# Finer input loads and waits at the start of a hand-synchronised AdaLN feed-forward kernel, a regrouped setup, and a split final output tile

A Trainium2 kernel in raw Bass, reviewed for correctness before it was run.

## The reference

~~~python
import numpy as np
import jax
import jax.numpy as jnp
def _softmax(x, axis=-1):
    return jax.nn.softmax(x, axis=axis)
def _gelu(x):
    return jax.nn.gelu(x, approximate=True)
def _silu(x):
    return jax.nn.silu(x)
def _sigmoid(x):
    return jax.nn.sigmoid(x)
def _layernorm(x, axis=-1, eps=1e-05):
    m = jnp.mean(x, axis=axis, keepdims=True)
    v = jnp.var(x, axis=axis, keepdims=True)
    return (x - m) / jnp.sqrt(v + eps)
def _scatter_add(tgt, idx, src, axis=0):
    return tgt.at[idx].add(src)
def _segment_sum(src, seg, n):
    return jax.ops.segment_sum(src, seg, n)
kernel_name = 'mk_adaln_ffn_d1_seqx_r4_780567'
def setup_inputs(seed: int=0):
    np.random.seed(seed)
    _w = jnp.asarray
    def _rec_inputs():
        import jax
        import jax.numpy as jnp
        _rk = jax.random.key(seed)
        x = -0.000125 + 0.9999 * jax.random.normal(jax.random.fold_in(_rk, 1), (16, 256, 256), jnp.float32)
        _lenS = 256 - jax.random.randint(jax.random.fold_in(_rk, 7), (16,), 0, max(1, 256 // 4) + 1, jnp.int32)
        _lenS2 = 256 - jax.random.randint(jax.random.fold_in(_rk, 8), (16,), 0, max(1, 256 // 4) + 1, jnp.int32)
        cond_1024 = 0.00513981 + 1.0024 * jax.random.normal(jax.random.fold_in(_rk, 11), (16, 256), jnp.float32)
        return (x, cond_1024)
    x, cond_1024 = _rec_inputs()
    def _L0_cond_setup():
        import jax, jax.numpy as jnp
        import numpy as np
        IN_FEATURES = 256
        OUT_FEATURES = 256
        BATCH = 32
        SEQ = 256
        EPS = 1e-08
        key = jax.random.key(seed)
        k1, k2, k3 = jax.random.split(key, 3)
        Efou = jax.random.normal(k1, (BATCH, SEQ, IN_FEATURES), dtype=jnp.float32)
        y = jax.random.normal(k2, (BATCH, IN_FEATURES), dtype=jnp.float32)
        weight = jax.random.normal(k3, (IN_FEATURES, OUT_FEATURES), dtype=jnp.float32)
        return {'Efou': Efou, 'y': y, 'weight': weight}
    _L0_cond_all = _L0_cond_setup()
    _L0_cond_in = {k: v for k, v in _L0_cond_all.items() if k in ('weight',)}
    del _L0_cond_all
    def _L0_ffn_setup():
        import jax, jax.numpy as jnp
        import numpy as np
        import math
        D_IN = 256
        FEATURES = (1024, 1024, 256)
        BATCH, SEQ = (8, 512)
        def _conn_dense(kernel_bool, x):
            w = jnp.where(kernel_bool, jnp.float32(1.0), jnp.float32(-1.0))
            return x @ w
        key = jax.random.key(seed)
        kx, kk0, kk1, kk2 = jax.random.split(key, 4)
        x = jax.random.normal(kx, (BATCH, SEQ, D_IN), dtype=jnp.float32)
        k0 = jax.random.randint(kk0, (2 * D_IN, FEATURES[0]), 0, 2).astype(jnp.bool_)
        k1 = jax.random.randint(kk1, (FEATURES[0], FEATURES[1]), 0, 2).astype(jnp.bool_)
        k2 = jax.random.randint(kk2, (FEATURES[1], FEATURES[2]), 0, 2).astype(jnp.bool_)
        s0 = jnp.asarray(1.0 / math.sqrt(2 * D_IN), dtype=jnp.float32)
        s1 = jnp.asarray(1.0 / math.sqrt(FEATURES[0]), dtype=jnp.float32)
        s2 = jnp.asarray(1.0 / math.sqrt(FEATURES[1]), dtype=jnp.float32)
        return {'x': x, 'k0': k0, 'k1': k1, 'k2': k2, 's0': s0, 's1': s1, 's2': s2}
    _L0_ffn_all = _L0_ffn_setup()
    _L0_ffn_in = {k: v for k, v in _L0_ffn_all.items() if k in ('k0', 'k1', 'k2', 's0', 's1', 's2')}
    del _L0_ffn_all
    return {'x': x, 'cond_1024': cond_1024, 'L0_cond_weight': _L0_cond_in['weight'], 'L0_ffn_k0': _L0_ffn_in['k0'], 'L0_ffn_k1': _L0_ffn_in['k1'], 'L0_ffn_k2': _L0_ffn_in['k2'], 'L0_ffn_s0': _L0_ffn_in['s0'], 'L0_ffn_s1': _L0_ffn_in['s1'], 'L0_ffn_s2': _L0_ffn_in['s2']}
def reference(x, cond_1024, L0_cond_weight, L0_ffn_k0, L0_ffn_k1, L0_ffn_k2, L0_ffn_s0, L0_ffn_s1, L0_ffn_s2):
    import jax
    import jax.numpy as jnp
    def _L0_cond_ref(Efou, y, weight):
        import jax, jax.numpy as jnp
        import numpy as np
        IN_FEATURES = 256
        OUT_FEATURES = 256
        BATCH = 32
        SEQ = 256
        EPS = 1e-08
        scale = 1.0 / np.sqrt(np.float32(weight.shape[0]))
        ys = y * scale
        d = jax.lax.rsqrt(jnp.einsum('bi,io->bo', ys * ys, weight * weight) + EPS)
        out = jnp.einsum('bsi,io->bso', Efou * ys[:, None, :], weight) * d[:, None, :]
        return out
    def _L0_ffn_ref(x, k0, k1, k2, s0, s1, s2):
        import jax, jax.numpy as jnp
        import numpy as np
        import math
        D_IN = 256
        FEATURES = (1024, 1024, 256)
        BATCH, SEQ = (8, 512)
        def _conn_dense(kernel_bool, x):
            w = jnp.where(kernel_bool, jnp.float32(1.0), jnp.float32(-1.0))
            return x @ w
        h = jnp.concatenate([x, -x], axis=-1)
        h = s0 * _conn_dense(k0, h)
        h = jax.nn.relu(h) * 2
        h = s1 * _conn_dense(k1, h)
        h = jax.nn.relu(h) * 2
        h = s2 * _conn_dense(k2, h)
        return h
    x = x + _L0_ffn_ref(_L0_cond_ref(x, cond_1024, L0_cond_weight), L0_ffn_k0, L0_ffn_k1, L0_ffn_k2, L0_ffn_s0, L0_ffn_s1, L0_ffn_s2)
    return x
_drawn_inputs = setup_inputs
def setup_inputs(seed=0):
    import zlib
    import numpy as np
    out = dict(_drawn_inputs(seed))
    spreads = {}
    factors = {}
    for name, (base, spread) in spreads.items():
        noise = np.random.default_rng([zlib.crc32(name.encode()), seed]).standard_normal(out[name].shape)
        drawn = base * np.exp(spread * noise) if base else spread * noise
        out[name] = jnp.asarray(drawn.astype(out[name].dtype))
    for name, factor in factors.items():
        out[name] = (out[name] * factor).astype(out[name].dtype)
    return out
~~~

## The kernel before

This version passed the check below.

~~~python
import concourse.bass as bass
from concourse import mybir
from contextlib import ExitStack
P = 128
BATCH, SEQ, D = 16, 256, 256
HID = 1024
EPS = 1e-8
ROWS = 512
CHUNKS = BATCH * SEQ // ROWS
PER = ROWS // SEQ
KD, KH = D // P, HID // P
WAKE = 6
RING = 4
WIDE = 2 * KH
def build(nc, x, cond, w, k0, k1, k2, s, out):
    fp32, fp32r, u8 = mybir.dt.float32, mybir.dt.float32r, mybir.dt.uint8
    ALU = mybir.AluOpType
    ACT = mybir.ActivationFunctionType
    ctx = ExitStack()
    with ctx:
        def sb(name, shape, dt=fp32):
            return ctx.enter_context(nc.sbuf_tensor(name, shape, dt))
        def banks(name, n):
            return [ctx.enter_context(nc.psum_tensor(f"{name}{i}", [P, ROWS], fp32)) for i in range(n)]
        def sem(name):
            return ctx.enter_context(nc.semaphore(name))
        x_sb = sb("x_sb", [P, CHUNKS, KD, ROWS])
        cond_sb = sb("cond_sb", [P, KD, BATCH])
        w_sb = sb("w_sb", [P, KD, D])
        s_sb = sb("s_sb", [P, 3])
        k0_sb = sb("k0_sb", [P, KH, 2, KD, P], u8)
        k1_sb = sb("k1_sb", [P, KH, KH, P], u8)
        k2_sb = sb("k2_sb", [P, KH, D], u8)
        ys = sb("ys", [P, KD, BATCH])
        ys2 = sb("ys2", [P, KD, BATCH])
        w2_sb = sb("w2_sb", [P, KD, D])
        var = sb("var", [P, KD, BATCH])
        root = sb("root", [P, KD, BATCH])
        rough = sb("rough", [P, KD, BATCH])
        step_a = sb("step_a", [P, KD, BATCH])
        step_b = sb("step_b", [P, KD, BATCH])
        demod = sb("demod", [P, KD, BATCH])
        idle = sb("idle", [P, ROWS], mybir.dt.bfloat16)
        gain = sb("gain", [P, 2])
        wt0 = sb("wt0", [P, KH, KD, P], fp32r)
        wt1 = sb("wt1", [P, KH, KH, P], fp32r)
        wt2 = sb("wt2", [P, KH, D], fp32r)
        xs = sb("xs", [P, 2, KD, ROWS])
        h0 = [sb(f"h0_{part}", [P, KD, ROWS], fp32r) for part in ("hi", "lo")]
        h1 = [sb(f"h1_{part}", [P, KH, ROWS], fp32r) for part in ("hi", "lo")]
        h2 = [sb(f"h2_{part}", [P, KH, ROWS], fp32r) for part in ("hi", "lo")]
        t_cond = sb("t_cond", [P, KD, ROWS])
        t_wide = sb("t_wide", [P, RING, ROWS])
        wide_ps = banks("wide_ps", RING)
        cond_ps = banks("cond_ps", KD)
        out_ps = banks("out_ps", KD)
        cond_in, w_in, s_in = sem("cond_in"), sem("w_in"), sem("s_in")
        x_in = [sem(f"x_in{c}") for c in range(CHUNKS)]
        k0_in, k1_in, k2_in = [sem("k0_in0"), sem("k0_in1")], [sem("k1_in0"), sem("k1_in1")], sem("k2_in")
        idle_made, root_table = sem("idle_made"), sem("root_table")
        ys_made, setup_v = sem("ys_made"), sem("setup_v")
        squares_made = sem("squares_made")
        var_summed, var_made, root_made, demod_made = (
            sem("var_summed"), sem("var_made"), sem("root_made"), sem("demod_made"))
        gain_made = sem("gain_made")
        wt0_made, wt1_made, wt2_made = sem("wt0_made"), sem("wt1_made"), sem("wt2_made")
        xs_made = sem("xs_made")
        cond_done = sem("cond_done")
        cond_scaled = sem("cond_scaled")
        cond_split = sem("cond_split")
        wide_done = sem("wide_done")
        wide_relu = sem("wide_relu")
        wide_split = sem("wide_split")
        hi_made = sem("hi_made")
        out_done = sem("out_done")
        y_made = sem("y_made")
        y_stored = sem("y_stored")
        block = ctx.enter_context(nc.Block())
        @block.sync
        def _(sp):
            sp.dma_start(w_sb[:], w).then_inc(w_in, 16)
            sp.dma_start(x_sb[:, 0], x[:, 0]).then_inc(x_in[0], 16)
            sp.dma_start(x_sb[:, 1], x[:, 1]).then_inc(x_in[1], 16)
            half = KH // 2
            for i in range(2):
                sp.dma_start(k0_sb[:, i * half:(i + 1) * half], k0[:, i * half:(i + 1) * half]).then_inc(k0_in[i], 16)
            for i in range(2):
                sp.dma_start(k1_sb[:, i * half:(i + 1) * half], k1[:, i * half:(i + 1) * half]).then_inc(k1_in[i], 16)
            sp.dma_start(k2_sb[:], k2).then_inc(k2_in, 16)
            for c in range(2, CHUNKS):
                sp.dma_start(x_sb[:, c], x[:, c]).then_inc(x_in[c], 16)
            def store(c):
                for m in range(KD):
                    sp.wait_ge(y_made, KD * c + m + 1)
                    sp.dma_start(out[:, c, m], x_sb[:, c, m]).then_inc(y_stored, 16)
            with sp.Fori(0, CHUNKS) as c:
                store(c)
            sp.wait_ge(y_stored, 16 * KD * CHUNKS)
        @block.gpsimd
        def _(pool):
            for m in range(KH):
                if m % (KH // 2) == 0:
                    pool.wait_ge(k1_in[m // (KH // 2)], 16)
                pool.tensor_scalar(wt1[:, m], k1_sb[:, m], 2.0, -1.0, ALU.mult, ALU.add).then_inc(wt1_made, 1)
            pool.wait_ge(k2_in, 16)
            pool.tensor_scalar(wt2[:], k2_sb[:], 2.0, -1.0, ALU.mult, ALU.add).then_inc(wt2_made, 1)
        @block.scalar
        def _(act):
            act.dma_start(cond_sb[:], cond).then_inc(cond_in, 16)
            act.dma_start(s_sb[:], s.to_broadcast([P, 3])).then_inc(s_in, 16)
            def modulate(c, slot=0):
                for kt in range(KD):
                    for b in range(PER):
                        last = act.activation(xs[:, slot, kt, b * SEQ:(b + 1) * SEQ], x_sb[:, c, kt, b * SEQ:(b + 1) * SEQ],
                                              ACT.Copy, scale=ys[:, kt, bass.ds(PER * c + b, 1)])
                last.then_inc(xs_made, 1)
            def scale_cond(c, first=False):
                for m in range(KD):
                    act.wait_ge(cond_done, KD * c + m + 1)
                    if not first:
                        act.wait_ge(cond_split, KD * (c - 1) + m + 1)
                    for b in range(PER):
                        last = act.activation(t_cond[:, m, b * SEQ:(b + 1) * SEQ], cond_ps[m][:, b * SEQ:(b + 1) * SEQ],
                                              ACT.Copy, scale=demod[:, m, bass.ds(PER * c + b, 1)])
                    last.then_inc(cond_scaled, 1)
            def relu(c, layer, first=False):
                for m in range(KH):
                    n = WIDE * c + KH * layer + m
                    act.wait_ge(wide_done, n + 1)
                    if not (first and m < RING):
                        act.wait_ge(wide_split, n - RING + 1)
                    act.activation(t_wide[:, m % RING], wide_ps[m % RING][:], ACT.Relu,
                                   scale=gain[:, layer:layer + 1]).then_inc(wide_relu, 1)
            act.wait_ge(idle_made, 1)
            act.activation(root[:, 0, 0:1], idle[:, 0:1], ACT.Sqrt).then_inc(root_table, 1)
            act.wait_ge(var_made, 1)
            act.wait_ge(root_table, 1)
            act.activation(root[:], var[:], ACT.Sqrt).then_inc(root_made, 1)
            act.wait_ge(ys_made, 1)
            act.wait_ge(x_in[1], 16)
            modulate(1, slot=1)
            act.wait_ge(demod_made, 1)
            scale_cond(0, first=True)
            act.wait_ge(gain_made, 1)
            relu(0, 0, first=True)
            scale_cond(1)
            for c in range(2, CHUNKS):
                act.wait_ge(x_in[c], 16)
            modulate(2)
            relu(0, 1)
            with act.Fori(1, CHUNKS - 2) as c:
                relu(c, 0)
                scale_cond(c + 1)
                modulate(c + 2)
                relu(c, 1)
            relu(CHUNKS - 2, 0)
            scale_cond(CHUNKS - 1)
            relu(CHUNKS - 2, 1)
            relu(CHUNKS - 1, 0)
            relu(CHUNKS - 1, 1)
        @block.vector
        def _(dve):
            def split(t, h, slot, ready, count):
                dve.tensor_copy(h[0][:, slot], t).then_inc(hi_made, 1)
                dve.wait_ge(hi_made, count)
                dve.tensor_tensor(h[1][:, slot], t, h[0][:, slot].bitcast(fp32), ALU.subtract).then_inc(ready, 1)
            def before(c):
                return (WIDE + KD) * c + KD
            def split_cond(c, at):
                for m in range(KD):
                    dve.wait_ge(cond_scaled, KD * c + m + 1)
                    split(t_cond[:, m], h0, m, cond_split, at + m + 1)
            def split_wide(c, layer, at):
                for m in range(KH):
                    dve.wait_ge(wide_relu, WIDE * c + KH * layer + m + 1)
                    split(t_wide[:, m % RING], (h1, h2)[layer], m, wide_split, at + m + 1)
            def finish(c):
                for m in range(KD):
                    dve.wait_ge(out_done, KD * c + m + 1)
                    dve.scalar_tensor_tensor(x_sb[:, c, m], out_ps[m][:], s_sb[:, 2:3], x_sb[:, c, m],
                                             ALU.mult, ALU.add).then_inc(y_made, 1)
            def fold(m):
                if m % (KH // 2) == 0:
                    dve.wait_ge(k0_in[m // (KH // 2)], 16)
                dve.tensor_tensor(wt0[:, m], k0_sb[:, m, 0], k0_sb[:, m, 1], ALU.subtract).then_inc(wt0_made, 1)
            dve.memset(idle[:], 0.0).then_inc(idle_made, 1)
            dve.wait_ge(cond_in, 16)
            dve.tensor_scalar(ys[:], cond_sb[:], float(D) ** -0.5, None, ALU.mult).then_inc(ys_made, 1)
            dve.wait_ge(ys_made, 1)
            dve.tensor_tensor(ys2[:], ys[:], ys[:], ALU.mult).then_inc(squares_made, 1)
            dve.wait_ge(w_in, 16)
            dve.tensor_tensor(w2_sb[:], w_sb[:], w_sb[:], ALU.mult).then_inc(squares_made, 1)
            dve.wait_ge(x_in[0], 16)
            for kt in range(KD):
                for b in range(PER):
                    last = dve.tensor_scalar(xs[:, 0, kt, b * SEQ:(b + 1) * SEQ], x_sb[:, 0, kt, b * SEQ:(b + 1) * SEQ],
                                             ys[:, kt, b:b + 1], None, ALU.mult)
            last.then_inc(xs_made, 1)
            dve.wait_ge(s_in, 16)
            dve.tensor_scalar(gain[:, 0:1], s_sb[:, 0:1], 4.0, None, ALU.mult).then_inc(gain_made, 1)
            dve.tensor_scalar(gain[:, 1:2], s_sb[:, 1:2], 2.0, None, ALU.mult).then_inc(setup_v, 1)
            dve.wait_ge(var_summed, 1)
            for m in range(KD):
                last = dve.tensor_scalar(var[:, m], out_ps[m][:, 0:BATCH], EPS, None, ALU.add)
            last.then_inc(var_made, 1)
            dve.wait_ge(root_made, 1)
            dve.reciprocal(rough[:], root[:]).then_inc(setup_v, 1)
            dve.wait_ge(setup_v, 2)
            dve.scalar_tensor_tensor(step_a[:], rough[:], -0.5, var[:], ALU.mult, ALU.mult).then_inc(setup_v, 1)
            dve.wait_ge(setup_v, 3)
            dve.tensor_tensor(step_b[:], step_a[:], rough[:], ALU.mult).then_inc(setup_v, 1)
            dve.wait_ge(setup_v, 4)
            dve.scalar_tensor_tensor(demod[:], step_b[:], 1.5, rough[:], ALU.add, ALU.mult).then_inc(demod_made, 1)
            fold(0)
            fold(1)
            split_cond(0, 0)
            for m in range(2, KH):
                fold(m)
            split_wide(0, 0, before(0))
            split_cond(1, before(0) + KH)
            split_wide(0, 1, before(0) + KH + KD)
            with dve.Fori(1, CHUNKS - 1) as c:
                split_wide(c, 0, before(c))
                split_cond(c + 1, before(c) + KH)
                finish(c - 1)
                split_wide(c, 1, before(c) + KH + KD)
            c = CHUNKS - 1
            split_wide(c, 0, before(c))
            finish(c - 1)
            split_wide(c, 1, before(c) + KH)
            finish(c)
        @block.tensor
        def _(pe):
            def project(c, first=False, slot=0):
                pe.wait_ge(xs_made, c + 1)
                for m in range(KD):
                    if not first:
                        pe.wait_ge(cond_scaled, KD * (c - 1) + m + 1)
                    for kt in range(KD):
                        mm = pe.matmul(cond_ps[m][:], w_sb[:, kt, m * P:(m + 1) * P], xs[:, slot, kt],
                                       start=(kt == 0), stop=(kt == KD - 1))
                    mm.then_inc(cond_done, 1)
            def layer1(c, first=False):
                for m in range(KH):
                    n = WIDE * c + m
                    if first:
                        pe.wait_ge(wt0_made, m + 1)
                    if not (first and m < RING):
                        pe.wait_ge(wide_relu, n - RING + 1)
                    for kt in range(KD):
                        if m == 0:
                            pe.wait_ge(cond_split, KD * c + kt + 1)
                        for part in range(2):
                            mm = pe.matmul(wide_ps[m % RING][:], wt0[:, m, kt], h0[part][:, kt],
                                           start=(kt == 0 and part == 0), stop=(kt == KD - 1 and part == 1))
                    mm.then_inc(wide_done, 1)
            def layer2(c, first=False):
                for m in range(KH):
                    n = WIDE * c + KH + m
                    if first:
                        pe.wait_ge(wt1_made, m + 1)
                    pe.wait_ge(wide_relu, n - RING + 1)
                    for kt in range(KH):
                        if m == 0:
                            pe.wait_ge(wide_split, WIDE * c + kt + 1)
                        for part in range(2):
                            mm = pe.matmul(wide_ps[m % RING][:], wt1[:, m, kt], h1[part][:, kt],
                                           start=(kt == 0 and part == 0), stop=(kt == KH - 1 and part == 1))
                    mm.then_inc(wide_done, 1)
            def layer3(c, first=False):
                if first:
                    pe.wait_ge(wt2_made, 1)
                else:
                    pe.wait_ge(y_made, KD * c)
                for m in range(KD):
                    for kt in range(KH):
                        if m == 0:
                            pe.wait_ge(wide_split, WIDE * c + KH + kt + 1)
                        for part in range(2):
                            mm = pe.matmul(out_ps[m][:], wt2[:, kt, m * P:(m + 1) * P], h2[part][:, kt],
                                           start=(kt == 0 and part == 0), stop=(kt == KH - 1 and part == 1))
                    mm.then_inc(out_done, 1)
            pe.wait_ge(idle_made, 1)
            for i in range(WAKE):
                pe.matmul(out_ps[0][:], idle[:, 0:P], idle[:], start=True, stop=True)
            pe.wait_ge(squares_made, 2)
            for m in range(KD):
                for kt in range(KD):
                    mm = pe.matmul(out_ps[m][:, 0:BATCH], w2_sb[:, kt, m * P:(m + 1) * P], ys2[:, kt],
                                   start=(kt == 0), stop=(kt == KD - 1))
            mm.then_inc(var_summed, 1)
            project(0, first=True)
            project(1, slot=1)
            layer1(0, first=True)
            layer2(0, first=True)
            layer1(1)
            project(2)
            layer3(0, first=True)
            layer2(1)
            with pe.Fori(2, CHUNKS - 1) as c:
                layer1(c)
                project(c + 1)
                layer3(c - 1)
                layer2(c)
            layer1(CHUNKS - 1)
            layer3(CHUNKS - 2)
            layer2(CHUNKS - 1)
            layer3(CHUNKS - 1)
def kernel(x, cond_1024, L0_cond_weight, L0_ffn_k0, L0_ffn_k1, L0_ffn_k2, L0_ffn_s0, L0_ffn_s1, L0_ffn_s2):
    import numpy as np
    import concourse.bacc as bacc
    from concourse.bass_utils import run_bass_kernel_spmd
    arrays = {
        "x": np.asarray(x).reshape(CHUNKS, ROWS, KD, P).transpose(3, 0, 2, 1),
        "cond": np.asarray(cond_1024).reshape(BATCH, KD, P).transpose(2, 1, 0),
        "w": np.asarray(L0_cond_weight).reshape(KD, P, D).transpose(1, 0, 2),
        "k0": np.asarray(L0_ffn_k0).reshape(2, KD, P, KH, P).transpose(2, 3, 0, 1, 4),
        "k1": np.asarray(L0_ffn_k1).reshape(KH, P, KH, P).transpose(1, 2, 0, 3),
        "k2": np.asarray(L0_ffn_k2).reshape(KH, P, D).transpose(1, 0, 2),
        "s": np.stack([np.asarray(v).reshape(()) for v in (L0_ffn_s0, L0_ffn_s1, L0_ffn_s2)]).reshape(1, 3),
    }
    arrays = {f"in_{name}_dram": np.ascontiguousarray(a) for name, a in arrays.items()}
    nc = bacc.Bacc("TRN2", target_bir_lowering=False, num_devices=1)
    args = [nc.dram_tensor(name, a.shape, mybir.dt.from_np(a.dtype), kind="ExternalInput").ap()
            for name, a in arrays.items()]
    args.append(nc.dram_tensor("out_0_dram", (P, CHUNKS, KD, ROWS), mybir.dt.float32, kind="ExternalOutput").ap())
    build(nc, *args)
    r = run_bass_kernel_spmd(nc, [arrays], core_ids=[0])
    y = r.results[0]["out_0_dram"]
    return np.ascontiguousarray(y.transpose(1, 3, 2, 0).reshape(BATCH, SEQ, D))
~~~

## The change

The change shortens both ends of the kernel. At the start, `w` and the first chunk of `x` arrive as separate DMAs per contraction tile, each with its own semaphore, so that squaring, modulation and the first matmuls can begin on the first half; the folding of `k0` is done in one run. At the end, the last output tile is computed, finished and stored in two column halves. The second half uses an idle projection bank, so TensorE can fill it while VectorE empties the first.

~~~diff
--- before.py
+++ after.py
@@ -11,8 +11,10 @@
 KD, KH = D // P, HID // P
 WAKE = 6
 RING = 4
 WIDE = 2 * KH
+def pieces(m, last):
+    return [(0, 0, ROWS // 2), (1, ROWS // 2, ROWS)] if last and m == KD - 1 else [(0, 0, ROWS)]
 def build(nc, x, cond, w, k0, k1, k2, s, out):
     fp32, fp32r, u8 = mybir.dt.float32, mybir.dt.float32r, mybir.dt.uint8
     ALU = mybir.AluOpType
     ACT = mybir.ActivationFunctionType
@@ -53,18 +55,23 @@
         t_wide = sb("t_wide", [P, RING, ROWS])
         wide_ps = banks("wide_ps", RING)
         cond_ps = banks("cond_ps", KD)
         out_ps = banks("out_ps", KD)
-        cond_in, w_in, s_in = sem("cond_in"), sem("w_in"), sem("s_in")
-        x_in = [sem(f"x_in{c}") for c in range(CHUNKS)]
+        def bank(m, piece):
+            return cond_ps[0] if piece else out_ps[m]
+        cond_in, s_in = sem("cond_in"), sem("s_in")
+        w_in = [sem(f"w_in{kt}") for kt in range(KD)]
+        x0_in = [sem(f"x0_in{kt}") for kt in range(KD)]
+        x_in = {c: sem(f"x_in{c}") for c in range(1, CHUNKS)}
         k0_in, k1_in, k2_in = [sem("k0_in0"), sem("k0_in1")], [sem("k1_in0"), sem("k1_in1")], sem("k2_in")
         idle_made, root_table = sem("idle_made"), sem("root_table")
         ys_made, setup_v = sem("ys_made"), sem("setup_v")
         squares_made = sem("squares_made")
         var_summed, var_made, root_made, demod_made = (
             sem("var_summed"), sem("var_made"), sem("root_made"), sem("demod_made"))
         gain_made = sem("gain_made")
         wt0_made, wt1_made, wt2_made = sem("wt0_made"), sem("wt1_made"), sem("wt2_made")
+        xs0_made = sem("xs0_made")
         xs_made = sem("xs_made")
         cond_done = sem("cond_done")
         cond_scaled = sem("cond_scaled")
         cond_split = sem("cond_split")
@@ -77,10 +84,12 @@
         y_stored = sem("y_stored")
         block = ctx.enter_context(nc.Block())
         @block.sync
         def _(sp):
-            sp.dma_start(w_sb[:], w).then_inc(w_in, 16)
-            sp.dma_start(x_sb[:, 0], x[:, 0]).then_inc(x_in[0], 16)
+            for kt in range(KD):
+                sp.dma_start(w_sb[:, kt], w[:, kt]).then_inc(w_in[kt], 16)
+            for kt in range(KD):
+                sp.dma_start(x_sb[:, 0, kt], x[:, 0, kt]).then_inc(x0_in[kt], 16)
             sp.dma_start(x_sb[:, 1], x[:, 1]).then_inc(x_in[1], 16)
             half = KH // 2
             for i in range(2):
                 sp.dma_start(k0_sb[:, i * half:(i + 1) * half], k0[:, i * half:(i + 1) * half]).then_inc(k0_in[i], 16)
@@ -88,15 +97,19 @@
                 sp.dma_start(k1_sb[:, i * half:(i + 1) * half], k1[:, i * half:(i + 1) * half]).then_inc(k1_in[i], 16)
             sp.dma_start(k2_sb[:], k2).then_inc(k2_in, 16)
             for c in range(2, CHUNKS):
                 sp.dma_start(x_sb[:, c], x[:, c]).then_inc(x_in[c], 16)
-            def store(c):
-                for m in range(KD):
-                    sp.wait_ge(y_made, KD * c + m + 1)
-                    sp.dma_start(out[:, c, m], x_sb[:, c, m]).then_inc(y_stored, 16)
-            with sp.Fori(0, CHUNKS) as c:
+            def store(c, last=False):
+                n = KD * c
+                for m in range(KD):
+                    for i, a, b in pieces(m, last):
+                        n += 1
+                        sp.wait_ge(y_made, n)
+                        sp.dma_start(out[:, c, m, a:b], x_sb[:, c, m, a:b]).then_inc(y_stored, 16)
+                return n
+            with sp.Fori(0, CHUNKS - 1) as c:
                 store(c)
-            sp.wait_ge(y_stored, 16 * KD * CHUNKS)
+            sp.wait_ge(y_stored, 16 * store(CHUNKS - 1, last=True))
         @block.gpsimd
         def _(pool):
             for m in range(KH):
                 if m % (KH // 2) == 0:
@@ -173,13 +186,16 @@
             def split_wide(c, layer, at):
                 for m in range(KH):
                     dve.wait_ge(wide_relu, WIDE * c + KH * layer + m + 1)
                     split(t_wide[:, m % RING], (h1, h2)[layer], m, wide_split, at + m + 1)
-            def finish(c):
-                for m in range(KD):
-                    dve.wait_ge(out_done, KD * c + m + 1)
-                    dve.scalar_tensor_tensor(x_sb[:, c, m], out_ps[m][:], s_sb[:, 2:3], x_sb[:, c, m],
-                                             ALU.mult, ALU.add).then_inc(y_made, 1)
+            def finish(c, last=False):
+                n = KD * c
+                for m in range(KD):
+                    for i, a, b in pieces(m, last):
+                        n += 1
+                        dve.wait_ge(out_done, n)
+                        dve.scalar_tensor_tensor(x_sb[:, c, m, a:b], bank(m, i)[:, a:b], s_sb[:, 2:3],
+                                                 x_sb[:, c, m, a:b], ALU.mult, ALU.add).then_inc(y_made, 1)
             def fold(m):
                 if m % (KH // 2) == 0:
                     dve.wait_ge(k0_in[m // (KH // 2)], 16)
                 dve.tensor_tensor(wt0[:, m], k0_sb[:, m, 0], k0_sb[:, m, 1], ALU.subtract).then_inc(wt0_made, 1)
@@ -187,16 +203,17 @@
             dve.wait_ge(cond_in, 16)
             dve.tensor_scalar(ys[:], cond_sb[:], float(D) ** -0.5, None, ALU.mult).then_inc(ys_made, 1)
             dve.wait_ge(ys_made, 1)
             dve.tensor_tensor(ys2[:], ys[:], ys[:], ALU.mult).then_inc(squares_made, 1)
-            dve.wait_ge(w_in, 16)
-            dve.tensor_tensor(w2_sb[:], w_sb[:], w_sb[:], ALU.mult).then_inc(squares_made, 1)
-            dve.wait_ge(x_in[0], 16)
-            for kt in range(KD):
+            for kt in range(KD):
+                dve.wait_ge(w_in[kt], 16)
+                dve.tensor_tensor(w2_sb[:, kt], w_sb[:, kt], w_sb[:, kt], ALU.mult).then_inc(squares_made, 1)
+            for kt in range(KD):
+                dve.wait_ge(x0_in[kt], 16)
                 for b in range(PER):
                     last = dve.tensor_scalar(xs[:, 0, kt, b * SEQ:(b + 1) * SEQ], x_sb[:, 0, kt, b * SEQ:(b + 1) * SEQ],
                                              ys[:, kt, b:b + 1], None, ALU.mult)
-            last.then_inc(xs_made, 1)
+                last.then_inc(xs0_made, 1)
             dve.wait_ge(s_in, 16)
             dve.tensor_scalar(gain[:, 0:1], s_sb[:, 0:1], 4.0, None, ALU.mult).then_inc(gain_made, 1)
             dve.tensor_scalar(gain[:, 1:2], s_sb[:, 1:2], 2.0, None, ALU.mult).then_inc(setup_v, 1)
             dve.wait_ge(var_summed, 1)
@@ -210,13 +227,11 @@
             dve.wait_ge(setup_v, 3)
             dve.tensor_tensor(step_b[:], step_a[:], rough[:], ALU.mult).then_inc(setup_v, 1)
             dve.wait_ge(setup_v, 4)
             dve.scalar_tensor_tensor(demod[:], step_b[:], 1.5, rough[:], ALU.add, ALU.mult).then_inc(demod_made, 1)
-            fold(0)
-            fold(1)
+            for m in range(KH):
+                fold(m)
             split_cond(0, 0)
-            for m in range(2, KH):
-                fold(m)
             split_wide(0, 0, before(0))
             split_cond(1, before(0) + KH)
             split_wide(0, 1, before(0) + KH + KD)
             with dve.Fori(1, CHUNKS - 1) as c:
@@ -227,17 +242,20 @@
             c = CHUNKS - 1
             split_wide(c, 0, before(c))
             finish(c - 1)
             split_wide(c, 1, before(c) + KH)
-            finish(c)
+            finish(c, last=True)
         @block.tensor
         def _(pe):
             def project(c, first=False, slot=0):
-                pe.wait_ge(xs_made, c + 1)
+                if not first:
+                    pe.wait_ge(xs_made, c)
                 for m in range(KD):
                     if not first:
                         pe.wait_ge(cond_scaled, KD * (c - 1) + m + 1)
                     for kt in range(KD):
+                        if first and m == 0:
+                            pe.wait_ge(xs0_made, kt + 1)
                         mm = pe.matmul(cond_ps[m][:], w_sb[:, kt, m * P:(m + 1) * P], xs[:, slot, kt],
                                        start=(kt == 0), stop=(kt == KD - 1))
                     mm.then_inc(cond_done, 1)
             def layer1(c, first=False):
@@ -266,27 +284,29 @@
                         for part in range(2):
                             mm = pe.matmul(wide_ps[m % RING][:], wt1[:, m, kt], h1[part][:, kt],
                                            start=(kt == 0 and part == 0), stop=(kt == KH - 1 and part == 1))
                     mm.then_inc(wide_done, 1)
-            def layer3(c, first=False):
+            def layer3(c, first=False, last=False):
                 if first:
                     pe.wait_ge(wt2_made, 1)
                 else:
                     pe.wait_ge(y_made, KD * c)
                 for m in range(KD):
-                    for kt in range(KH):
-                        if m == 0:
-                            pe.wait_ge(wide_split, WIDE * c + KH + kt + 1)
-                        for part in range(2):
-                            mm = pe.matmul(out_ps[m][:], wt2[:, kt, m * P:(m + 1) * P], h2[part][:, kt],
-                                           start=(kt == 0 and part == 0), stop=(kt == KH - 1 and part == 1))
-                    mm.then_inc(out_done, 1)
+                    for i, a, b in pieces(m, last):
+                        for kt in range(KH):
+                            if m == 0:
+                                pe.wait_ge(wide_split, WIDE * c + KH + kt + 1)
+                            for part in range(2):
+                                mm = pe.matmul(bank(m, i)[:, a:b], wt2[:, kt, m * P:(m + 1) * P],
+                                               h2[part][:, kt, a:b],
+                                               start=(kt == 0 and part == 0), stop=(kt == KH - 1 and part == 1))
+                        mm.then_inc(out_done, 1)
             pe.wait_ge(idle_made, 1)
             for i in range(WAKE):
                 pe.matmul(out_ps[0][:], idle[:, 0:P], idle[:], start=True, stop=True)
-            pe.wait_ge(squares_made, 2)
-            for m in range(KD):
-                for kt in range(KD):
+            for kt in range(KD):
+                pe.wait_ge(squares_made, kt + 2)
+                for m in range(KD):
                     mm = pe.matmul(out_ps[m][:, 0:BATCH], w2_sb[:, kt, m * P:(m + 1) * P], ys2[:, kt],
                                    start=(kt == 0), stop=(kt == KD - 1))
             mm.then_inc(var_summed, 1)
             project(0, first=True)
@@ -304,9 +324,9 @@
                 layer2(c)
             layer1(CHUNKS - 1)
             layer3(CHUNKS - 2)
             layer2(CHUNKS - 1)
-            layer3(CHUNKS - 1)
+            layer3(CHUNKS - 1, last=True)
 def kernel(x, cond_1024, L0_cond_weight, L0_ffn_k0, L0_ffn_k1, L0_ffn_k2, L0_ffn_s0, L0_ffn_s1, L0_ffn_s2):
     import numpy as np
     import concourse.bacc as bacc
     from concourse.bass_utils import run_bass_kernel_spmd
~~~

## The check

The check is the build for the chip, then a run in the instruction-level simulator with its race detector on. The run must end, and the outputs must be finite and agree with the reference within bounds. The ways it can end:

A. it passes
B. a data race: two accesses to the same memory (SBUF, PSUM or DRAM) that nothing orders, a PSUM bank conflict among them
C. a semaphore race: a wait that different increments can meet, or an increment or clear that is not ordered with a wait and can change what the wait sees
D. deadlock or hang: instructions wait on each other for ever, whether the build finds the cycle, the simulator stops, or the run times out
E. NaN or inf turns up in an output or on the way
F. wrong values: finite, but they differ from the reference by more than the check allows
G. a read of memory that was never written or still holds another tile's data, or an access out of bounds
H. the build refuses the kernel: no space, an operand or instruction that the hardware rules do not allow, or a check of the builder such as low-precision accumulation
I. the chip stops the program with an error

## The review, before the run

**Borrowed PSUM bank (least trusted).** `bank(m, piece)` returns `cond_ps[0]` for the second half of the last tile.
- Its last writer before that is `project(7)`, and its last readers are the two activations of `scale_cond(7)`.
- The order is explicit. `cond_scaled` leads to `split_cond(7)` on VectorE, then to `cond_split`. TensorE waits on that in `layer1(7)` with `pe.wait_ge(cond_split, KD * c + kt + 1)`, ahead of `layer3(7)`.
- No projection follows, so nothing else uses the bank.
- Its first matmul has `start` true, which by the Trainium skill's PSUM page clears the written-bits over that bank, so old sums cannot leak in.
- VectorE reads `out_ps[1][:, 0:256]` while TensorE writes `cond_ps[0][:, 256:512]`. Eight `[P, 512]` fp32 tensors fill eight banks, so these are different banks and cannot collide.

**Reuse of `out_ps` in the last chunk.** `pe.wait_ge(y_made, KD * c)` waits for 14, which means `finish(6)` has read both banks.

**Counts at the tail.**
- Chunks 0 to 6 give 14 increments of `out_done`. The last chunk gives 15 (m=0), 16 (first half) and 17 (second half).
- `finish(7, last=True)` starts at n=14 and waits for 15, 16, 17 in the same order.
- `y_made` follows the same numbers, and `store` waits for them.
- The SP loop now covers 0 to 6 with 14 stores, and three follow. `store` returns 17, so the wait is 272, and 17 DMAs of 16 give 272.
- In loops `n = KD * c` followed by `n += 1` gives 2c+1 and 2c+2, the old values.

**Half-tile columns.** Output bank, `h2[part][:, kt, a:b]`, `x_sb[:, c, m, a:b]` and `out[:, c, m, a:b]` share `a:b`. The store of columns 0:256 runs beside a VectorE write to 256:512, which is disjoint.

**`xs_made` and `xs0_made`.**
- VectorE now increments only `xs0_made`, twice. `project(0)` waits for kt+1 before each first use.
- Only `modulate(c)` for c=1..7 increments `xs_made`, so its value is c when chunk c is ready. `project(c)` waits for c, so the dropped `+ 1` is right.
- Slot 0 is rewritten by `modulate(2)` after `scale_cond(0)` has waited on `cond_done`, so `project(0)` has finished reading.

**Split loads.**
- VectorE waits on `w_in[kt]` before squaring each slice and on `x0_in[kt]` before each modulation.
- `squares_made` reaches 1 for `ys2`, then 2 and 3. TensorE waits for `kt + 2`, so slice kt and `ys2` are ready. Having seen 3, TensorE may also read all of `w_sb` in `project(0)`.
- `x_in` is a dictionary over 1..7. ScalarE uses keys 1 and 2..7, and no use of key 0 is left. `finish(0)` is on VectorE, which has waited for both halves of chunk 0.

**Interleaved variance groups.** The loop is now kt outer, m inner, so two groups are open at once, but in `out_ps[0]` and `out_ps[1]`. The start flag of one cannot clear the other's bits. The last matmul still raises `var_summed`, and matmuls complete in order.

**Moved folds.** All eight `fold(m)` precede `split_cond(0, 0)`. They wait only for `k0_in`. `demod_made` is raised earlier, so ScalarE and `project(1)` proceed, and `layer1(0)` waits for VectorE without VectorE waiting for it. `hi_made` counts are untouched because `fold` does not use it.

**Shapes, space, numerics.** SBUF allocation is unchanged and about 43 semaphores are used. The halves have 256 columns inside one bank. The arithmetic is unchanged for each element.

The remaining doubt is an unseen builder rule or the detector's granularity.

A 93%, B 2%, C 1%, D 1%, E 0.5%, F 1%, G 0.5%, H 1%, I 0%.

Forecast: A

## The result

The version passed the check.

## An earlier try

An earlier version of this change failed with a data race:

~~~text
PsumBankConflict: PSUM bank conflict (core 0): DVE READ(out_ps1) and the earlier PE WRITE(out_ps1) both use PSUM bank 7, partitions 0-31, and nothing orders them: the earlier instruction is PE instruction #1594 and engine DVE is only synchronized with PE instructions through #1578. Two engines may not access one 2048-byte PSUM bank within the same 32-partition quadrant at the same time, reads included and whether or not their bytes overlap (here partitions 0-127 on PE and 0-127 on DVE): the bank is one single-ported RAM per partition and the hardware does not arbitrate. On trn2 the NEFF runs to completion and NRT reports TRAINIUM_NC_ERROR_TYPE_PSUM_COLLISION (NRT_EXEC_COMPLETED_WITH_ERR, code 1004), a colliding read can return corrupted data and a colliding Activation or DVE write is mostly dropped; measured for every pairing of a PE write, an Activation read or write and a DVE read or write in one block, clean across quadrants and across banks. Order the two with a semaphore wait, or put them on different banks. (neuron-cc's scheduler fences such pairs, in a pass concourse does not run; Tile serializes the accesses to each PSUM bank.)
[cut]
~~~

From that version to this one:

~~~diff
--- before.py
+++ after.py
@@ -13,7 +13,7 @@
 RING = 4
 WIDE = 2 * KH
 def pieces(m, last):
-    return [(0, ROWS // 2), (ROWS // 2, ROWS)] if last and m == KD - 1 else [(0, ROWS)]
+    return [(0, 0, ROWS // 2), (1, ROWS // 2, ROWS)] if last and m == KD - 1 else [(0, 0, ROWS)]
 def build(nc, x, cond, w, k0, k1, k2, s, out):
     fp32, fp32r, u8 = mybir.dt.float32, mybir.dt.float32r, mybir.dt.uint8
     ALU = mybir.AluOpType
@@ -56,6 +56,8 @@
         wide_ps = banks("wide_ps", RING)
         cond_ps = banks("cond_ps", KD)
         out_ps = banks("out_ps", KD)
+        def bank(m, piece):
+            return cond_ps[0] if piece else out_ps[m]
         cond_in, s_in = sem("cond_in"), sem("s_in")
         w_in = [sem(f"w_in{kt}") for kt in range(KD)]
         x0_in = [sem(f"x0_in{kt}") for kt in range(KD)]
@@ -99,7 +101,7 @@
             def store(c, last=False):
                 n = KD * c
                 for m in range(KD):
-                    for a, b in pieces(m, last):
+                    for i, a, b in pieces(m, last):
                         n += 1
                         sp.wait_ge(y_made, n)
                         sp.dma_start(out[:, c, m, a:b], x_sb[:, c, m, a:b]).then_inc(y_stored, 16)
@@ -188,10 +190,10 @@
             def finish(c, last=False):
                 n = KD * c
                 for m in range(KD):
-                    for a, b in pieces(m, last):
+                    for i, a, b in pieces(m, last):
                         n += 1
                         dve.wait_ge(out_done, n)
-                        dve.scalar_tensor_tensor(x_sb[:, c, m, a:b], out_ps[m][:, a:b], s_sb[:, 2:3],
+                        dve.scalar_tensor_tensor(x_sb[:, c, m, a:b], bank(m, i)[:, a:b], s_sb[:, 2:3],
                                                  x_sb[:, c, m, a:b], ALU.mult, ALU.add).then_inc(y_made, 1)
             def fold(m):
                 if m % (KH // 2) == 0:
@@ -289,12 +291,12 @@
                 else:
                     pe.wait_ge(y_made, KD * c)
                 for m in range(KD):
-                    for a, b in pieces(m, last):
+                    for i, a, b in pieces(m, last):
                         for kt in range(KH):
                             if m == 0:
                                 pe.wait_ge(wide_split, WIDE * c + KH + kt + 1)
                             for part in range(2):
-                                mm = pe.matmul(out_ps[m][:, a:b], wt2[:, kt, m * P:(m + 1) * P],
+                                mm = pe.matmul(bank(m, i)[:, a:b], wt2[:, kt, m * P:(m + 1) * P],
                                                h2[part][:, kt, a:b],
                                                start=(kt == 0 and part == 0), stop=(kt == KH - 1 and part == 1))
                         mm.then_inc(out_done, 1)
~~~

## Which parts matter

Each of these was run through the same check:

- the change without its part at lines 276 to 308 (from `for kt in range(KH):`) of the kernel before: failed with a data race ("RaceCondition: Single-core race (core 0) / READ(w2_sb) without proper synchronization with prior op WRITE(w2_sb) which is DVE instruction #5, but this READ is only synchronized with DVE instructions through #4. / Prior Instruction I-508 : DVE TensorTensor wait:S[w_in1]>=16 out=[dt.float32@w2_sb_set+256:[[512, 128], [1, 256]]] in=[dt.float32@w_sb_set+256:[[512, 128], [1, 256]], dt.float32@w_sb_set+256:[[512, 128], [1, 256]]] op=AluOpType.mult  update:S[squares_made]++1")

## Why

**The second half of the last tile.** The earlier try decides this place. It wrote both halves of the m=1 output into `out_ps[m][:, a:b]`. The tool then reported `DVE READ(out_ps1) and the earlier PE WRITE(out_ps1) both use PSUM bank 7`, "whether or not their bytes overlap".

VectorE was synchronised through PE instruction #1578, and the conflicting write was #1594. The gap of 16 matches one half, which is 8 `kt` steps times 2 parts with no wait between them. So `out_done` ordered the finished half correctly. What it could not order was the following half in the same bank, which TensorE could be filling while VectorE read.

The present version changes the place through `return cond_ps[0] if piece else out_ps[m]`. The first half is read from `out_ps[1]` while the second is written to `cond_ps[0]`, a different bank.

**Whether the borrowed bank is free.** ScalarE is its last reader, in `scale_cond(7)`.
- The release travels through `last.then_inc(cond_scaled, 1)`, then `split_cond(7)` on VectorE.
- TensorE meets it at `pe.wait_ge(cond_split, KD * c + kt + 1)` in `layer1(7)`, which comes before `layer3(7)` in TensorE's order.
- No `project` follows.
- The half opens with `start` true, so the old projection sums are not added to it.

**The split squares.** `w2_sb` is now made by two instructions, so `squares_made` rises to 3 and not 2. The wait moved inside the loop as `pe.wait_ge(squares_made, kt + 2)`: value 2 admits slice 0, value 3 admits slice 1.

The run with lines 276 to 308 left as before keeps `pe.wait_ge(squares_made, 2)`. It failed with `READ(w2_sb) without proper synchronization`. The prior operation is the instruction with `wait:S[w_in1]>=16`, which squares slice 1. VectorE's increments were finer but the wait kept the old number.

That run also left out the split in `layer3` and the `last=True` call. It says nothing about those, because the race was the first thing reported.

**The order of the variance loop.** With `kt` outside, two accumulation groups are open together. They are `out_ps[0]` and `out_ps[1]`, two banks, so the start of one leaves the other's written-bits alone. Had both lain in one bank, the second start would have cleared the first group's bits and its `kt=1` product would have replaced the sum (not run).

**Renumbered waits.** VectorE no longer increments `xs_made`, so it holds c once chunk c is modulated, and `pe.wait_ge(xs_made, c)` fits. With the old `c + 1`, TensorE would stop at `project(1)` waiting for 2. The second increment comes from `modulate(2)`, which follows `relu(0, 0)` in ScalarE's order. That `relu` waits for `layer1(0)`, which follows `project(1)` in TensorE's order, so neither could move (not run).

**The tail counts.** `out_done` and `y_made` both reach 17: 14 from chunks 0 to 6, then 15, 16 and 17. `store` returns 17, so SP waits for 272. The old `16 * KD * CHUNKS` is 256, one store short (not run).

**Not settled.** No run isolates the `x0_in` split, the moved folds, the `xs0_made` waits or the tail counts. They rest on reading the code and on the one pass of the whole.

## On a chip

The pass shows ordering and values in the simulator, but no timing was shown. Whether the smaller loads and half-width pieces save time on a chip is open: the Trainium skill's SBUF page gives every DMA transfer a fixed cost of about 2 µs, and the code now issues three more of them.

## The review in hindsight

The forecast was right. The deciding step was the first item. It named the borrowed bank as least trusted, traced its release through `cond_scaled`, `cond_split` and the wait in `layer1(7)`, and then noted that VectorE reads `out_ps[1]` "while TensorE writes `cond_ps[0][:, 256:512]`". That is the very overlap on which the earlier try failed when both halves shared `out_ps[1]`.

The line on `squares_made` ("reaches 1 for `ys2`, then 2 and 3. TensorE waits for `kt + 2`") is the count that the run with a part left out confirms.

Two things could have been fuller. The `xs_made` item calls the dropped `+ 1` right without following what the old value would do, which by the code would be a hang at `project(1)`. The review also counts 272 at the tail without comparing it with the old 256.

## What to carry to other kernels

When one output tile is split so that one engine reads the first piece while TensorE fills the second, put the pieces in different PSUM banks. Disjoint columns of one bank still conflict where the two accesses share a 32-partition quadrant, and a semaphore on the first piece does not order the second. If a bank is borrowed for this, trace its last reader to a wait on TensorE ahead of the new write. When one producing instruction is split into several that each increment, recount every wait on that semaphore, because a wait left at the old number can let the reader in before the last piece is written.
